# A change to a kernel

A Trainium2 kernel in raw Bass. Each change is traced through the code before it is run; then its result is given, and at the end why.

## The inputs

From the reference program:

~~~python
kernel_name = 'mk_xattn_seq_d1_seqx_r8_1af5b7'
_drawn_inputs = setup_inputs
def setup_inputs(seed: int=0):
    np.random.seed(seed)
    _w = jnp.asarray
    def _rec_inputs():
        import jax
        import jax.numpy as jnp
        _rk = jax.random.key(seed)
        x = -0.0002928 + 1 * jax.random.normal(jax.random.fold_in(_rk, 1), (16, 100, 128), jnp.float32)
        _lenS = 100 - jax.random.randint(jax.random.fold_in(_rk, 7), (16,), 0, max(1, 100 // 4) + 1, jnp.int32)
        _lenS2 = 1444 - jax.random.randint(jax.random.fold_in(_rk, 8), (16,), 0, max(1, 1444 // 4) + 1, jnp.int32)
        _ctx_1024P = jax.random.normal(jax.random.fold_in(_rk, 11), (16, 16, 128), jnp.float32)
        _ctx_1024c = jax.random.dirichlet(jax.random.fold_in(_rk, 511), 0.3 * jnp.ones((16,), jnp.float32), (16, 1444))
        _ctx_1024t = jnp.einsum('bsk,bkd->bsd', _ctx_1024c, _ctx_1024P)
        _ctx_1024t = _ctx_1024t * jax.lax.rsqrt(jnp.mean(jnp.square(_ctx_1024t)) + 1e-12) * 0.953939
        ctx_1024 = -1.39393e-06 + 0.999914 * (_ctx_1024t + 0.3 * jax.random.normal(jax.random.fold_in(_rk, 611), (16, 1444, 128), jnp.float32))
        return (x, ctx_1024)
    x, ctx_1024 = _rec_inputs()
    def _L0_xattn_setup():
        import jax, jax.numpy as jnp
        import numpy as np
        NUM_HEADS = 16
        NEG = jnp.float32(-2 ** 32 + 1)
        key = jax.random.key(seed)
        ks = jax.random.split(key, 6)
        B, S, D = (2, 256, 128)
        init = (2.0 / (D + D)) ** 0.5
        return {'queries': jax.random.normal(ks[0], (B, S, D), jnp.float32), 'keys': jax.random.normal(ks[1], (B, S, D), jnp.float32), 'values': jax.random.normal(ks[2], (B, S, D), jnp.float32), 'Wq': jax.random.normal(ks[3], (D, D), jnp.float32) * init, 'bq': jnp.zeros((D,), jnp.float32), 'Wk': jax.random.normal(ks[4], (D, D), jnp.float32) * init, 'bk': jnp.zeros((D,), jnp.float32), 'Wv': jax.random.normal(ks[5], (D, D), jnp.float32) * init, 'bv': jnp.zeros((D,), jnp.float32)}
    _L0_xattn_all = _L0_xattn_setup()
    _L0_xattn_in = {k: v for k, v in _L0_xattn_all.items() if k in ('Wq', 'bq', 'Wk', 'bk', 'Wv', 'bv')}
    del _L0_xattn_all
    return {'x': x, 'ctx_1024': ctx_1024, 'L0_xattn_Wq': _L0_xattn_in['Wq'], 'L0_xattn_bq': _L0_xattn_in['bq'], 'L0_xattn_Wk': _L0_xattn_in['Wk'], 'L0_xattn_bk': _L0_xattn_in['bk'], 'L0_xattn_Wv': _L0_xattn_in['Wv'], 'L0_xattn_bv': _L0_xattn_in['bv']}
def setup_inputs(seed=0):
    import zlib
    import numpy as np
    out = dict(_drawn_inputs(seed))
    spreads = {'L0_xattn_bq': (0.0, 0.8), 'L0_xattn_bk': (0.0, 2.0), 'L0_xattn_bv': (0.0, 0.1)}
    factors = {}
    for name, (base, spread) in spreads.items():
        noise = np.random.default_rng([zlib.crc32(name.encode()), seed]).standard_normal(out[name].shape)
        drawn = base * np.exp(spread * noise) if base else spread * noise
        out[name] = jnp.asarray(drawn.astype(out[name].dtype))
    for name, factor in factors.items():
        out[name] = (out[name] * factor).astype(out[name].dtype)
    return out
~~~

## The kernel

This version passes the check below. Parts that the changes do not touch are left out, as marked.

~~~python
from contextlib import ExitStack
import concourse.bass as bass
from concourse import mybir
F32 = mybir.dt.float32
F32R = mybir.dt.float32r
I32 = mybir.dt.int32
ALU = mybir.AluOpType
ACT = mybir.ActivationFunctionType
AX = mybir.AxisListType
P = 128
BANK = 512
SLOTS = 4
HEADS = 16
QUAD = 4
PAIR = 2
VCOLS = 32
TILE = 64
SCORE_SLOTS = 3
PROB_SLOTS = 6
LEAD = 3
BOUND_LIMIT = 60.0
DEN_FLOOR = 1e-30
WARM_UPS = 9
NEG = float(2 ** 32)
# ... lines 25 to 36 left out
):
    B, SQ, D = x.shape
    SK = ctxT.shape[2]
    DH = D // HEADS
    SCALE = 1.0 / DH ** 0.5
    KT = -(-SK // P)
    SKP = KT * P
    QUADS = HEADS // QUAD
    PAIRS = HEADS // PAIR
    HALVES = 2
    HALF_PAIRS = PAIRS // HALVES
    HALF_QUADS = QUADS // HALVES
    UNITS = KT * HALVES
    TILES = P // TILE
    TILE_HEADS = QUAD // TILES
    TCOLS = TILE_HEADS * SQ
    QCOLS = QUAD * SQ
    PCOLS = PAIR * SQ
    VW = D + 1
    VGROUP = 3
    VGROUPS = KT // VGROUP
    KCHUNKS = SKP // BANK
    QB = 4
    QGROUPS = B // QB
    assert D == P and DH * QUAD == 32 and VGROUP * VW <= BANK and HALF_PAIRS * VCOLS == P
    assert UNITS % SCORE_SLOTS == 0 and UNITS % PROB_SLOTS == 0 and B % 2 == 0 and B % QB == 0
    assert LEAD == SCORE_SLOTS and UNITS % LEAD == 0
    assert QB * SQ <= BANK and 2 * QB * SQ <= SK and QGROUPS <= QUADS and QCOLS <= BANK and HALVES * PCOLS <= BANK
    EARLY_UNITS = VGROUPS // HALF_QUADS
    CYCLE = LEAD
    CYCLES = UNITS // CYCLE
    Q_BANKS = (0, 5, 6, 7)
    K_BANKS = (1, 2, 3)
    V_BANKS = (0, 1, 2, 3)
    Q_SPREAD_BANK = 4
    K_SPREAD_BANKS = (4, 5, 6, 7)
    assert SLOTS * DH == 32 and TILES in (1, HALF_QUADS) and HALF_QUADS * QCOLS == HALF_PAIRS * PCOLS
    REPLICAS = SLOTS * QUADS
    Q_HIGH, Q_LOW, K_HIGH, K_LOW = range(4)
    ctx = ExitStack()
    with ctx:
        def sb(name, shape, dt=F32):
            return ctx.enter_context(nc.sbuf_tensor(name, shape, dt))
        def sem(name):
            return ctx.enter_context(nc.semaphore(name))
# ... lines 82 to 89 left out
        ident = sb("ident", [P, P])
# ... lines 91 to 105 left out
        keep = sb("keep", [P, KT])
        values = sb("values", [P, 2, KT, PAIRS, VCOLS])
        probs = sb("probs", [P, PROB_SLOTS, HALF_QUADS, QCOLS])
        o_sb = sb("o_sb", [P, HALVES * PCOLS])
        inv_den = sb("inv_den", [SQ, HALVES * PAIR, HALF_PAIRS])
        o_norm = sb("o_norm", [SQ, D])
        x_sb = sb("x_sb", [SQ, B, D])
        q_sum = sb("q_sum", [SQ, B])
        q_mask = sb("q_mask", [SQ, B])
# ... lines 115 to 124 left out
        g_mask = probs[:].rearrange("p a b c -> p (a b c)")[:, 0:SKP]
        g_scores = probs[:].rearrange("p a b c -> p (a b c)")[0:SQ, SKP:2 * SKP]
        g_probsT = values[:, 1].rearrange("p a b c -> p (a b c)")[:, 0:KT * P].rearrange("p (n q) -> p n q", q=P)
        g_query = o_sb[:, 0:SQ]
        g_out = o_norm
        g_stat = sb("g_stat", [SQ, 4])
        xT_sb = values[:, 1].rearrange("p a b c -> p (a b c)")[:, 0:B * SQ]
        q_high = k_parts[:, 1, 0:QGROUPS, 0:QB * SQ]
        q_low = k_parts[:, 1, 0:QGROUPS, QB * SQ:2 * QB * SQ]
        psum = ctx.enter_context(nc.psum_tensor("psum", [P, SCORE_SLOTS * HALF_QUADS + 2, BANK], F32))
        scores_ps = psum[:, 0:SCORE_SLOTS * HALF_QUADS, :].rearrange("p (a b) c -> p a b c", b=HALF_QUADS)
        o_ps = psum[:, SCORE_SLOTS * HALF_QUADS, :]
        work_ps = psum[:, SCORE_SLOTS * HALF_QUADS + 1, :]
        first_xT_loaded = sem("first_xT_loaded")
        xT_loaded = sem("xT_loaded")
        wq_loaded = sem("wq_loaded")
        bq_loaded = sem("bq_loaded")
# ... lines 142 to 147 left out
        pads_zeroed = sem("pads_zeroed")
# ... lines 149 to 161 left out
        first_k_selected = sem("first_k_selected")
        first_k_spread = sem("first_k_spread")
        q_replicated = sem("q_replicated")
        q_masked = sem("q_masked")
        first_projected = sem("first_projected")
        first_evacuated = sem("first_evacuated")
        work_filled = sem("work_filled")
        work_free = sem("work_free")
# ... lines 170 to 181 left out
        o_copied = sem("o_copied")
        den_read = sem("den_read")
        den_inverted = sem("den_inverted")
        o_half_normed = sem("o_half_normed")
        out_ready = sem("out_ready")
        out_stored = sem("out_stored")
        bound_made = sem("bound_made")
# ... lines 189 to 192 left out
        path_chosen = sem("path_chosen")
        g_loaded = sem("g_loaded")
# ... lines 195 to 207 left out
        g_out_made = sem("g_out_made")
        g_stored = sem("g_stored")
        FIRST_WORKS = KCHUNKS + VGROUPS + KCHUNKS
        WORKS = VGROUPS + 1 + KCHUNKS
        def works_before(b):
            if isinstance(b, int) and b == 0:
                return 0
            skipped = KCHUNKS if isinstance(b, int) and b == B - 1 else 0
            return FIRST_WORKS + WORKS * (b - 1) - skipped
        def pairs_loop(eng, first, last, body):
            with nc.Fori(0, (last - first) // 2, engines=[eng.engine], hint_back_edge=True) as i:
                for k in range(2):
                    body(first + k + 2 * i, (first + k) % 2)
        def general_path(eng, body, after=lambda: None):
            eng.wait_ge(path_chosen, 1)
            passed = eng.value_load(bounded[0:1, 0:1], min_val=0, max_val=B)
            with eng.If(passed < B):
                with nc.Fori(0, B, engines=[eng.engine]) as b:
                    body(b)
                after()
        def row(ap, b):
            return ap[b] if isinstance(b, int) else ap[bass.ds(b, 1)].rearrange("a p n -> (a p) n")
        def x_rows(b):
            return x_sb[:, b, :] if isinstance(b, int) else x_sb[:, bass.ds(b, 1), :].rearrange("q a d -> q (a d)")
        block = ctx.enter_context(nc.Block())
        @block.sync
        def _(sp):
            def load_keys(b, parity):
                sp.dma_start(keyT[:, parity, 0:SK], row(ctxT, b)).then_inc(key_loaded[parity], 16)
            def replicate(parity, source, slots):
                for t in range(QUADS):
                    for s in slots:
                        sp.dma_start(k_parts[s:P:SLOTS, parity, t, 0:SK].bitcast(F32),
                                     source[t:P:QUADS, :].bitcast(F32)).then_inc(k_replicated, 16)
            def spread_keys(b, parity):
                sp.wait_ge(k_high_ready, b + 1)
                replicate(parity, k_high, (0, 2))
                sp.wait_ge(k_low_ready, b + 1)
                replicate(parity, k_low, (1, 3))
            def store(b):
                sp.wait_ge(out_ready, b + 1)
                sp.dma_start(row(out, b), x_rows(b)).then_inc(out_stored, 16)
            sp.dma_start(wk_sb[:], Wk).then_inc(wk_loaded, 16)
            for c in range(KCHUNKS):
                end = min((c + 1) * BANK, SK)
# ... lines 253 to 258 left out
            for ready, count, source, slots in ((q_relued, 2 * QGROUPS, q_high, (0, 1)), (q_split, 3, q_low, (2, 3))):
                sp.wait_ge(ready, count)
                for t in range(QUADS):
                    for n in slots:
                        sp.dma_start(
                            query_rep[n:P:SLOTS, t, :].rearrange("p (g n) -> p g n", n=QB * SQ).bitcast(F32),
                            source[t:P:QUADS].bitcast(F32)).then_inc(q_replicated, 16)
            sp.wait_ge(first_evacuated, KCHUNKS + VGROUPS)
            load_keys(2, 0)
            sp.wait_ge(first_q_selected, 1)
            sp.wait_ge(q_replicated, 16 * REPLICAS)
            spread_keys(1, 1)
            sp.wait_ge(work_filled, KCHUNKS + VGROUPS)
            load_keys(3, 1)
            sp.wait_ge(scores_ready, UNITS)
            spread_keys(2, 0)
            def batch(b, parity, load=True, spread=True):
                if load:
                    sp.wait_ge(work_filled, works_before(b) + VGROUPS)
                    load_keys(b + 3, 1 - parity)
                if spread:
                    sp.wait_ge(scores_ready, UNITS * (b + 1))
                    spread_keys(b + 2, parity)
                store(b - 1)
            pairs_loop(sp, 1, B - 3, batch)
            batch(B - 3, (B - 3) % 2, load=False)
            store(B - 3)
            store(B - 2)
            store(B - 1)
            sp.wait_ge(out_stored, 16 * B)
            def general(b):
                sp.dma_start(x_rows(b), row(x, b)).then_inc(g_loaded, 16)
                sp.dma_start(keyT[:, 0, 0:SK], row(ctxT, b)).then_inc(g_loaded, 16)
                sp.wait_ge(g_out_made, b + 1)
                sp.dma_start(row(out, b), g_out[:]).then_inc(g_stored, 16)
            general_path(sp, general, lambda: sp.wait_ge(g_stored, 16 * B))
        @block.gpsimd
        def _(pool):
            selected = selectors[:].bitcast(F32)
            nc.gpsimd.memset(selected, 0.0).then_inc(selecting, 1)
            pool.wait_ge(selecting, 1)
            for kind, copies in ((Q_HIGH, slice(0, 2)), (Q_LOW, slice(2, 4)),
# ... lines 301 to 319 left out
            pool.wait_ge(ident_ready, 2)
            nc.gpsimd.memset(values[:, 0, :, :, PAIR * DH + 1:], 0.0).then_inc(values_zeroed, 1)
            nc.gpsimd.memset(k_parts[:, :, :, SK:SKP].bitcast(F32), 0.0).then_inc(pads_zeroed, 1)
            pool.wait_ge(q_projected, QGROUPS)
            nc.gpsimd.memset(values[:, 1, :, :, PAIR * DH + 1:], 0.0).then_inc(values_zeroed, 1)
        @block.scalar
        def _(act):
# ... lines 327 to 358 left out
            def batch(b, parity):
                for u in range(UNITS):
                    act.wait_ge(scores_ready, UNITS * b + u + 1)
                    if not isinstance(b, int) or b > 0 or u >= PROB_SLOTS:
                        act.wait_ge(pv_done, UNITS * b + u + 1 - PROB_SLOTS)
                    nc.scalar.activation(probs[:, u % PROB_SLOTS], scores_ps[:, u % SCORE_SLOTS, :, 0:QCOLS],
                                         ACT.Exp, scale=SCALE).then_inc(probs_ready, 1)
# ... lines 366 to 368 left out
            def general(b):
                with nc.Fori(0, HEADS, engines=[act.engine]) as h:
                    n = b * HEADS + h
                    act.wait_ge(g_masked, 4 * n + 4)
                    nc.scalar.activation(g_scores[:, 0:SK], g_scores[:, 0:SK], ACT.Exp, bias=g_stat[:, 1:2],
                                         accum_out=g_stat[:, 2:3]).then_inc(g_exped, 1)
            general_path(act, general)
        @block.tensor
        def _(pe):
            def work(index):
                if not isinstance(index, int) or index > 0:
                    pe.wait_ge(work_free, index)
# ... lines 381 to 389 left out
                    mm = nc.tensor.matmul(bank[m:m + VCOLS, n * VW:(n + 1) * VW],
                                          keyT[:, parity, at + m:at + m + VCOLS], wv_sb[:], start=True, stop=True)
                return mm
            def transpose_outputs():
                for n in range(HALVES * PAIR):
                    mm = nc.tensor.transpose(work_ps[0:SQ, n * P:(n + 1) * P], o_sb[:, n * SQ:(n + 1) * SQ],
                                             ident[:])
                return mm
            def prepare(b, parity, k, index):
                if k == 0:
                    pe.wait_ge(key_loaded[parity], 8 * (b - parity) + 16 * parity)
                work(index)
                if k < KCHUNKS:
                    mm = project_keys(work_ps, parity, k)
                else:
                    for n in range(VGROUP):
                        mm = project_values(work_ps, parity, k - KCHUNKS, n)
                mm.then_inc(work_filled, 1)
# ... lines 408 to 428 left out
            def value_products(b, parity, u):
                kt, half = divmod(u, HALVES)
                if u == 0:
                    pe.wait_ge(v_ready, (KT + 1) * (b + 1))
                    if not isinstance(b, int) or b > 0:
                        pe.wait_ge(o_copied, b)
                pe.wait_ge(probs_ready, UNITS * b + u + 1)
                for c in range(HALF_PAIRS):
                    n, tile = divmod(c, TILES)
                    mm = nc.tensor.matmul(
                        o_ps[c * VCOLS:(c + 1) * VCOLS, half * PCOLS:(half + 1) * PCOLS],
                        values[:, parity, kt, half * HALF_PAIRS + c, :],
                        probs[:, u % PROB_SLOTS, tile, n * PCOLS:(n + 1) * PCOLS],
                        start=(u == 0), stop=(kt == KT - 1), skip_group_check=True)
                mm.then_inc(pv_done, 1)
            NEXT, AFTER = 1, 2
            OUTPUTS = (-1, 0)
            KEYS = tuple((c, AFTER) for c in range(KCHUNKS))
            VALUES = tuple((KCHUNKS + g, NEXT) for g in range(VGROUPS))
            SIDE_WORK = tuple((step,) for step in VALUES + KEYS + (OUTPUTS,))
            FIRST_SIDE_WORK = (((0, NEXT), (1, NEXT)), ((2, NEXT),), *((step,) for step in VALUES), KEYS[0:2], KEYS[2:])
            LAST_SIDE_WORK = ((), (OUTPUTS,)) + ((),) * (CYCLES - 2)
            assert CYCLES == len(SIDE_WORK) == len(FIRST_SIDE_WORK) == len(LAST_SIDE_WORK)
            def batch(b, parity, first=False, last=False, keys=True):
                used = works_before(b)
                side = FIRST_SIDE_WORK if first else LAST_SIDE_WORK if last else SIDE_WORK
                def next_scores(u):
                    if u < UNITS:
                        scores(b, parity, u)
                    elif not last:
                        scores(b + 1, 1 - parity, u - UNITS)
                def side_work(step):
                    nonlocal used
                    k, ahead = step
                    if step == OUTPUTS:
                        work(used)
                        pe.wait_ge(o_copied, b)
                        transpose_outputs().then_inc(work_filled, 1)
                        used = used + 1
                    elif keys or ahead == NEXT:
                        prepare(b + ahead, (parity + ahead) % 2, k, used)
                        used = used + 1
                for cycle in range(CYCLES):
                    units = range(cycle * CYCLE, (cycle + 1) * CYCLE)
                    for step in side[cycle][:-1]:
                        side_work(step)
                    for u in units:
                        next_scores(u + LEAD)
                    for step in side[cycle][-1:]:
                        side_work(step)
                    if last and cycle == CYCLES // 2:
                        check_batches(used)
                    if last and cycle == CYCLES // 2 + 1:
                        count_batches()
                    for u in units:
                        value_products(b, parity, u)
                return used
# ... lines 486 to 558 left out
            batch(B - 3, (B - 3) % 2)
            batch(B - 2, (B - 2) % 2, keys=False)
            used = batch(B - 1, 1, last=True)
            pe.wait_ge(path_chosen, 1)
            pe.wait_ge(o_copied, B)
            transpose_outputs().then_inc(work_filled, 1)
            def general(b):
                pe.wait_ge(g_loaded, 32 * (b + 1))
                for c in range(KCHUNKS):
                    nc.tensor.matmul(psum[:, c, :], wk_mixed[:], keyT[:, 0, c * BANK:(c + 1) * BANK],
                                     start=True, stop=True)
                    nc.tensor.matmul(psum[:, KCHUNKS + c, :], ones[:], keyT[:, 0, c * BANK:(c + 1) * BANK],
                                     start=True, stop=True).then_inc(g_projected, 1)
                pe.wait_ge(g_keys_made, 3 * (b + 1))
                for kt in range(KT):
                    c, n = divmod(kt, BANK // P)
                    nc.tensor.matmul(psum[:, c, n * P:(n + 1) * P], keyT[:, 0, kt * P:(kt + 1) * P],
                                     wv_sb[:, 0:D], start=True, stop=True).then_inc(g_values_projected, 1)
                with nc.Fori(0, HEADS, engines=[pe.engine]) as h:
                    n = b * HEADS + h
                    pe.wait_ge(g_prepared, 2 * (b + 1))
                    pe.wait_ge(g_query_made, n + 1)
                    for c in range(KCHUNKS):
                        mm = nc.tensor.matmul(psum[0:SQ, c, :], g_query, g_keys[:, c * BANK:(c + 1) * BANK],
                                              start=True, stop=True)
                    mm.then_inc(g_scored, 1)
                    pe.wait_ge(g_exped, n + 1)
                    for kt in range(KT):
                        c, m = divmod(kt, BANK // P)
                        mm = nc.tensor.transpose(psum[:, KCHUNKS + c, m * P:m * P + SQ],
                                                 g_scores[:, kt * P:(kt + 1) * P], ident[0:SQ, 0:SQ])
                    mm.then_inc(g_transposed, 1)
                    pe.wait_ge(g_copied, n + 1)
                    for kt in range(KT):
                        mm = nc.tensor.matmul(work_ps[0:SQ, 0:DH], g_probsT[:, kt, 0:SQ],
                                              g_values[:, kt, bass.ds(h * DH, DH)],
                                              start=(kt == 0), stop=(kt == KT - 1))
                    mm.then_inc(g_summed, 1)
            general_path(pe, general)
        @block.vector
        def _(dve):
            v = nc.vector
            def read_keys(b, c, index, before=True):
                end = min((c + 1) * BANK, SK)
                filled, free, bank = (work_filled, work_free, work_ps) if before else \
                    (first_projected, first_evacuated, psum[:, K_BANKS[c], :])
                if c == 0 and before:
                    dve.wait_ge(k_high_ready, b)
                    dve.wait_ge(k_cent_ready, b)
                dve.wait_ge(filled, index + 1)
                v.tensor_scalar(k_raw[:, c * BANK:end], bank[:, 0:end - c * BANK], bk_sb[:], None,
                                ALU.add, ALU.max, accum_out=k_chunk_max[:, c:c + 1]).then_inc(free, 1)
# ... lines 611 to 623 left out
            def bound_scores(b, parity):
                at = slice(b, b + 1) if isinstance(b, int) else bass.ds(b, 1)
                v.tensor_tensor(bound_terms[:, at], k_max[:, parity:parity + 1], q_max[:, at], ALU.mult
                                ).then_inc(bound_made, 1)
            def finish_values(b, parity, g, index, before=True):
                rows = slice(g * VGROUP, (g + 1) * VGROUP)
                filled, free, bank = (work_filled, work_free, work_ps) if before else \
                    (first_projected, first_evacuated, psum[:, V_BANKS[g], :])
                dve.wait_ge(filled, index + 1)
                work = bank[:, 0:VGROUP * VW].rearrange("p (n w) -> p n w", w=VW)
                v.tensor_scalar(keep[:, rows], work[:, :, D], 0.0, None, ALU.not_equal).then_inc(keep_ready, 1)
                v.tensor_tensor(v_biased[:, g % 2], work[:, :, 0:D],
                                bv_sb[:].unsqueeze(1).to_broadcast([P, VGROUP, D]), ALU.add
                                ).then_inc(free, 1)
                dve.wait_ge(keep_ready, VGROUPS * b + g + 1)
                dve.wait_ge(free, index + 1)
                for n in range(VGROUP):
                    kt = g * VGROUP + n
                    v.tensor_scalar(values[:, parity, kt, :, 0:PAIR * DH],
                                    v_biased[:, g % 2, n].rearrange("p (a w) -> p a w", w=PAIR * DH),
                                    0.0, keep[:, kt:kt + 1], ALU.max, ALU.mult).then_inc(v_ready, 1)
            def finish_keep(b, parity):
                v.tensor_copy(values[:, parity, :, :, PAIR * DH],
                              keep[:].unsqueeze(2).to_broadcast([P, KT, PAIRS])).then_inc(v_ready, 1)
                at = slice(b, b + 1) if isinstance(b, int) else bass.ds(b, 1)
                v.tensor_reduce(kept_keys[:, at], keep[:], AX.X, ALU.add).then_inc(kept_counted, 1)
            def spread_queries(b, parity):
                src = query_rep[:, :, b * SQ:(b + 1) * SQ] if isinstance(b, int) else \
                    query_rep[:, :, bass.ds(b * SQ, SQ)]
                for t in range(QUADS):
                    ins = v.tensor_tensor(
                        query_bd[:, parity, t, :].rearrange("p (h q) -> p h q", h=TILE_HEADS),
                        src[:, t].bitcast(F32).unsqueeze(1).to_broadcast([P, TILE_HEADS, SQ]),
                        blockmask[:].unsqueeze(2).to_broadcast([P, TILE_HEADS, SQ]), ALU.mult)
                ins.then_inc(qbd_ready, 1)
            def copy_outputs(b):
                dve.wait_ge(pv_done, UNITS * (b + 1))
                v.tensor_copy(o_sb[:], o_ps[:, 0:HALVES * PCOLS]).then_inc(o_copied, 1)
            def finish_outputs(b, index):
                dve.wait_ge(work_filled, index + 1)
                t = work_ps[0:SQ, :].rearrange("q (rj c w) -> q rj c w", c=HALF_PAIRS, w=VCOLS)
                v.tensor_scalar(inv_den[:], t[:, :, :, PAIR * DH], DEN_FLOOR, None, ALU.max).then_inc(den_read, 1)
                dve.wait_ge(den_read, b + 1)
                v.reciprocal(inv_den[:], inv_den[:]).then_inc(den_inverted, 1)
                dve.wait_ge(den_inverted, b + 1)
                o = o_norm[:].rearrange("q (r c j d) -> q r c j d", r=HALVES, c=HALF_PAIRS, j=PAIR)
                t = work_ps[0:SQ, :].rearrange("q (r j c w) -> q r j c w", r=HALVES, j=PAIR, w=VCOLS)
                i = inv_den[:].rearrange("q (r j) c -> q r j c", j=PAIR)
                for j, done in ((0, o_half_normed), (1, work_free)):
                    v.tensor_tensor(o[:, :, :, j, :], t[:, :, j, :, j * DH:(j + 1) * DH],
                                    i[:, :, j, :].unsqueeze(3).to_broadcast([SQ, HALVES, HALF_PAIRS, DH]),
                                    ALU.mult).then_inc(done, 1)
                dve.wait_ge(o_half_normed, b + 1)
                dve.wait_ge(work_free, index + 1)
                at = slice(b, b + 1) if isinstance(b, int) else bass.ds(b, 1)
                v.scalar_tensor_tensor(out=x_rows(b), in0=o_norm[:], scalar=q_mask[:, at], in1=x_rows(b),
                                       op0=ALU.mult, op1=ALU.add).then_inc(out_ready, 1)
            def split_keys(b, parity, used):
                max_keys(b, parity, used)
                if isinstance(b, int) and b == 1:
                    dve.wait_ge(first_k_selected, KCHUNKS * QUADS)
                else:
                    dve.wait_ge(k_replicated, 16 * REPLICAS * (b - 1))
                center_keys(k_high, parity, k_high_ready)
                center_keys(k_cent, parity, k_cent_ready)
            def finish_keys(b):
                dve.wait_ge(k_high_ready, b + 1)
                dve.wait_ge(k_cent_ready, b + 1)
                low_keys(k_low_ready)
            def first_batch():
# ... lines 694 to 700 left out
                dve.wait_ge(mask_step, 1 + QUAD)
                dve.wait_ge(q_replicated, 16 * REPLICAS)
                spread_queries(1, 1)
                for g in range(1, VGROUPS):
                    finish_values(1, 1, g, used + g)
                finish_keep(1, 1)
                max_queries()
                bound_scores(0, 0)
                bound_scores(1, 1)
                mask_queries()
                used = used + VGROUPS
                for c in range(KCHUNKS):
                    read_keys(2, c, used + c)
                split_keys(2, 0, used + KCHUNKS)
            def batch(b, parity, last=False, keys=True):
                used = works_before(b)
                copy_outputs(b - 1)
                if last:
                    finish_outputs(b - 1, used)
                    return used + 1
                finish_keys(b + 1)
                for g in range(VGROUPS):
                    finish_values(b + 1, 1 - parity, g, used + g)
                    if g == 0:
                        spread_queries(b + 1, 1 - parity)
                finish_keep(b + 1, 1 - parity)
                bound_scores(b + 1, 1 - parity)
                used = used + VGROUPS
                if keys:
                    for c in range(KCHUNKS):
                        read_keys(b + 2, c, used + c)
                    used = used + KCHUNKS
                    split_keys(b + 2, parity, used)
                finish_outputs(b - 1, used)
            def mask_queries():
                dve.wait_ge(x_loaded, 16)
                v.tensor_reduce(q_sum[:], x_sb[:], AX.X, ALU.add).then_inc(q_masked, 1)
                dve.wait_ge(q_masked, 2)
                v.tensor_scalar(q_mask[:], q_sum[:], 0.0, None, ALU.not_equal).then_inc(q_masked, 1)
                dve.wait_ge(q_masked, 3)
            def max_queries():
                v.tensor_reduce(q_max[:], queryT[:].rearrange("p (b q) -> p b q", b=B), AX.X, ALU.max
                                ).then_inc(q_masked, 1)
                dve.wait_ge(q_masked, 1)
            def low_queries(groups, at):
                relued = queryT[:].rearrange("p (g n) -> p g n", n=QB * SQ)
                v.tensor_tensor(q_low[:, groups, at], relued[:, groups, at], q_high[:, groups, at].bitcast(F32),
                                ALU.subtract).then_inc(q_split, 1)
            def mix_columns(target, source, done):
                v.tensor_copy(target[:].rearrange("d (i t) -> d i t", t=QUADS),
                              source[:].rearrange("d (t i) -> d i t", t=QUADS)).then_inc(done, 1)
# ... lines 752 to 781 left out
            pairs_loop(dve, 1, B - 3, batch)
            batch(B - 3, (B - 3) % 2)
            batch(B - 2, (B - 2) % 2, keys=False)
            used = batch(B - 1, 1, last=True)
            dve.wait_ge(checks_summed, 1)
            v.tensor_reduce(batch_checks[:, 0:1], work_ps[0:B, 0:HEADS], AX.X, ALU.max).then_inc(check_step, 1)
            v.tensor_scalar(batch_checks[:, 2:3], work_ps[0:B, HEADS:HEADS + 1], 0.5, None, ALU.is_ge
                            ).then_inc(check_step, 1)
# ... lines 790 to 794 left out
                            ).then_inc(check_step, 1)
            dve.wait_ge(checks_summed, 2)
            v.tensor_copy(bounded[:], work_ps[0:1, 0:1]).then_inc(path_chosen, 1)
            copy_outputs(B - 1)
            finish_outputs(B - 1, used)
            def flat(ap, parts=P):
                return ap.rearrange("p (c n) -> p c n", n=BANK)
            def general(b):
                at = bass.ds(b, 1)
                dve.wait_ge(g_projected, KCHUNKS * (b + 1))
                v.tensor_scalar(flat(g_keys[:]), psum[:, 0:KCHUNKS, :], bk_sb[:], 0.0, ALU.add, ALU.max
                                ).then_inc(g_keys_made, 1)
                v.tensor_scalar(flat(g_keep[:]), psum[:, KCHUNKS:2 * KCHUNKS, :], 0.0, None, ALU.not_equal
                                ).then_inc(g_keys_made, 1)
                dve.wait_ge(g_keys_made, 3 * b + 2)
                v.tensor_scalar(g_mask, g_keep[:], -1.0, NEG, ALU.add, ALU.mult).then_inc(g_keys_made, 1)
                dve.wait_ge(g_values_projected, KT * (b + 1))
                for c in range(KCHUNKS):
                    n = BANK // P
                    ins = v.tensor_tensor(g_values[:, c * n:(c + 1) * n, :],
                                          psum[:, c, :].rearrange("p (n w) -> p n w", w=D),
                                          bv_sb[:].unsqueeze(1).to_broadcast([P, n, D]), ALU.add)
                ins.then_inc(g_prepared, 1)
                dve.wait_ge(g_prepared, 2 * b + 1)
                v.tensor_scalar(g_values, g_values, 0.0, None, ALU.max).then_inc(g_prepared, 1)
                with nc.Fori(0, HEADS, engines=[dve.engine]) as h:
                    n = b * HEADS + h
                    dve.wait_ge(g_keys_made, 3 * (b + 1))
                    v.tensor_scalar(g_query, queryT[:, bass.ds(b * SQ, SQ)], head_sum[:, bass.ds(h, 1)], None,
                                    ALU.mult).then_inc(g_query_made, 1)
                    dve.wait_ge(g_scored, n + 1)
                    v.scalar_tensor_tensor(out=flat(g_scores, SQ), in0=psum[0:SQ, 0:KCHUNKS, :], scalar=SCALE,
                                           in1=flat(g_keep[0:SQ, :]), op0=ALU.mult, op1=ALU.mult
                                           ).then_inc(g_masked, 1)
                    dve.wait_ge(g_masked, 4 * n + 1)
                    v.tensor_tensor(g_scores, g_scores, g_mask[0:SQ], ALU.add).then_inc(g_masked, 1)
                    dve.wait_ge(g_masked, 4 * n + 2)
                    v.tensor_reduce(g_stat[:, 0:1], g_scores[:, 0:SK], AX.X, ALU.max).then_inc(g_masked, 1)
                    dve.wait_ge(g_masked, 4 * n + 3)
                    v.memset(g_scores[:, SK:SKP], 0.0)
                    v.tensor_scalar(g_stat[:, 1:2], g_stat[:, 0:1], -1.0, None, ALU.mult).then_inc(g_masked, 1)
                    dve.wait_ge(g_exped, n + 1)
                    v.reciprocal(g_stat[:, 3:4], g_stat[:, 2:3]).then_inc(g_inverted, 1)
                    dve.wait_ge(g_transposed, n + 1)
                    for c in range(KCHUNKS):
                        m = BANK // P
                        ins = v.tensor_copy(g_probsT[:, c * m:(c + 1) * m, 0:SQ],
                                            psum[:, KCHUNKS + c, :].rearrange("p (n q) -> p n q", q=P)[:, :, 0:SQ])
                    ins.then_inc(g_copied, 1)
                    dve.wait_ge(g_summed, n + 1)
                    dve.wait_ge(g_inverted, n + 1)
                    v.tensor_scalar(g_out[:, bass.ds(h * DH, DH)], work_ps[0:SQ, 0:DH], g_stat[:, 3:4], None,
                                    ALU.mult).then_inc(g_head_done, 1)
                dve.wait_ge(g_head_done, HEADS * (b + 1))
                v.scalar_tensor_tensor(out=g_out[:], in0=g_out[:], scalar=q_mask[:, at],
                                       in1=x_rows(b),
                                       op0=ALU.mult, op1=ALU.add).then_inc(g_out_made, 1)
                dve.wait_ge(g_stored, 16 * (b + 1))
            general_path(dve, general)
def kernel(**inputs):
# ... lines 855 to 870 left out
    args = [nc.dram_tensor(f"in_{name}", value.shape, mybir.dt.from_np(value.dtype), kind="ExternalInput").ap()
            for name, value in arrays.items()]
    args.append(nc.dram_tensor("out", a["x"].shape, F32, kind="ExternalOutput").ap())
# ... lines 874 to 877 left out
~~~

## The check

Each version is built for the chip and then run in the instruction-level simulator with its race detector on. The run must end, and the outputs must be finite and agree with the reference within bounds. A version can fail by a data race, a semaphore race, a deadlock, NaN or inf, wrong values, a read of memory that it has not written, or a refusal by the build. The simulator fills memory that was never written with NaN and refuses most reads of bytes that still belong to an earlier tile.

## Change 1, to the kernel above

~~~diff
--- before.py
+++ after.py
@@ -62,6 +62,9 @@
     assert UNITS % SCORE_SLOTS == 0 and UNITS % PROB_SLOTS == 0 and B % 2 == 0 and B % QB == 0
     assert LEAD == SCORE_SLOTS and UNITS % LEAD == 0
     assert QB * SQ <= BANK and 2 * QB * SQ <= SK and QGROUPS <= QUADS and QCOLS <= BANK and HALVES * PCOLS <= BANK
+    SPANS = 4
+    SPAN = SQ // SPANS
+    assert SPANS * SPAN == SQ and SPAN <= 32 and HALVES * PAIR * SPANS * 32 == BANK and VCOLS == 32
     EARLY_UNITS = VGROUPS // HALF_QUADS
     CYCLE = LEAD
     CYCLES = UNITS // CYCLE
@@ -106,9 +109,11 @@
         keep = sb("keep", [P, KT])
         values = sb("values", [P, 2, KT, PAIRS, VCOLS])
         probs = sb("probs", [P, PROB_SLOTS, HALF_QUADS, QCOLS])
-        o_sb = sb("o_sb", [P, HALVES * PCOLS])
-        inv_den = sb("inv_den", [SQ, HALVES * PAIR, HALF_PAIRS])
-        o_norm = sb("o_norm", [SQ, D])
+        turned = sb("turned", [P, HALVES, PAIR, SPANS, VCOLS])
+        inv_den = sb("inv_den", [P, HALVES, PAIR, SPANS])
+        o_norm = sb("o_norm", [P, HALVES, SPANS, PAIR * DH])
+        residual = sb("residual", [P, 2, HALVES, SPANS, PAIR * DH])
+        row_mask = sb("row_mask", [P, SPANS, B])
         x_sb = sb("x_sb", [SQ, B, D])
         q_sum = sb("q_sum", [SQ, B])
         q_mask = sb("q_mask", [SQ, B])
@@ -125,8 +130,8 @@
         g_mask = probs[:].rearrange("p a b c -> p (a b c)")[:, 0:SKP]
         g_scores = probs[:].rearrange("p a b c -> p (a b c)")[0:SQ, SKP:2 * SKP]
         g_probsT = values[:, 1].rearrange("p a b c -> p (a b c)")[:, 0:KT * P].rearrange("p (n q) -> p n q", q=P)
-        g_query = o_sb[:, 0:SQ]
-        g_out = o_norm
+        g_query = turned[:].rearrange("p h j g w -> p (h j g w)")[:, 0:SQ]
+        g_out = o_norm[0:SQ].rearrange("q h g e -> q (h g e)")
         g_stat = sb("g_stat", [SQ, 4])
         xT_sb = values[:, 1].rearrange("p a b c -> p (a b c)")[:, 0:B * SQ]
         q_high = k_parts[:, 1, 0:QGROUPS, 0:QB * SQ]
@@ -135,6 +140,7 @@
         scores_ps = psum[:, 0:SCORE_SLOTS * HALF_QUADS, :].rearrange("p (a b) c -> p a b c", b=HALF_QUADS)
         o_ps = psum[:, SCORE_SLOTS * HALF_QUADS, :]
         work_ps = psum[:, SCORE_SLOTS * HALF_QUADS + 1, :]
+        o_spans = o_ps.rearrange("p (h j g r) -> p h j g r", h=HALVES, j=PAIR, g=SPANS)
         first_xT_loaded = sem("first_xT_loaded")
         xT_loaded = sem("xT_loaded")
         wq_loaded = sem("wq_loaded")
@@ -162,7 +168,11 @@
         first_k_selected = sem("first_k_selected")
         first_k_spread = sem("first_k_spread")
         q_replicated = sem("q_replicated")
+        q_summed = sem("q_summed")
         q_masked = sem("q_masked")
+        q_maxed = sem("q_maxed")
+        rows_masked = sem("rows_masked")
+        residual_loaded = sem("residual_loaded")
         first_projected = sem("first_projected")
         first_evacuated = sem("first_evacuated")
         work_filled = sem("work_filled")
@@ -182,6 +192,7 @@
         o_copied = sem("o_copied")
         den_read = sem("den_read")
         den_inverted = sem("den_inverted")
+        den_masked = sem("den_masked")
         o_half_normed = sem("o_half_normed")
         out_ready = sem("out_ready")
         out_stored = sem("out_stored")
@@ -208,7 +219,7 @@
         g_out_made = sem("g_out_made")
         g_stored = sem("g_stored")
         FIRST_WORKS = KCHUNKS + VGROUPS + KCHUNKS
-        WORKS = VGROUPS + 1 + KCHUNKS
+        WORKS = VGROUPS + KCHUNKS
         def works_before(b):
             if isinstance(b, int) and b == 0:
                 return 0
@@ -244,9 +255,25 @@
                 replicate(parity, k_high, (0, 2))
                 sp.wait_ge(k_low_ready, b + 1)
                 replicate(parity, k_low, (1, 3))
-            def store(b):
+            def by_spans(ap, b, c):
+                return row(ap, b).rearrange("(g r) (h c e) -> c r h g e", r=SPAN, h=HALVES, e=PAIR * DH)[c]
+            def load_residual(b, parity):
+                for c in range(HALF_PAIRS):
+                    at = c * VCOLS
+                    sp.dma_start(residual[at:at + SPAN, parity], by_spans(x, b, c)).then_inc(residual_loaded, 16)
+            def store(b, parity):
                 sp.wait_ge(out_ready, b + 1)
-                sp.dma_start(row(out, b), x_rows(b)).then_inc(out_stored, 16)
+                for c in range(HALF_PAIRS):
+                    at = c * VCOLS
+                    sp.dma_start(by_spans(out, b, c), residual[at:at + SPAN, parity]).then_inc(out_stored, 16)
+            def spread_masks():
+                sp.wait_ge(q_masked, 1)
+                sp.wait_ge(pads_zeroed, 4)
+                for c in range(HALF_PAIRS):
+                    for g in range(SPANS):
+                        at = c * VCOLS
+                        sp.dma_start(row_mask[at:at + SPAN, g, :], q_mask[g * SPAN:(g + 1) * SPAN, :]
+                                     ).then_inc(rows_masked, 16)
             sp.dma_start(wk_sb[:], Wk).then_inc(wk_loaded, 16)
             for c in range(KCHUNKS):
                 end = min((c + 1) * BANK, SK)
@@ -268,29 +295,33 @@
             sp.wait_ge(first_q_selected, 1)
             sp.wait_ge(q_replicated, 16 * REPLICAS)
             spread_keys(1, 1)
+            spread_masks()
+            load_residual(0, 0)
+            load_residual(1, 1)
             sp.wait_ge(work_filled, KCHUNKS + VGROUPS)
             load_keys(3, 1)
             sp.wait_ge(scores_ready, UNITS)
             spread_keys(2, 0)
             def batch(b, parity, load=True, spread=True):
+                store(b - 1, 1 - parity)
                 if load:
                     sp.wait_ge(work_filled, works_before(b) + VGROUPS)
                     load_keys(b + 3, 1 - parity)
+                sp.wait_ge(out_stored, 16 * HALF_PAIRS * b)
+                load_residual(b + 1, 1 - parity)
                 if spread:
                     sp.wait_ge(scores_ready, UNITS * (b + 1))
                     spread_keys(b + 2, parity)
-                store(b - 1)
             pairs_loop(sp, 1, B - 3, batch)
             batch(B - 3, (B - 3) % 2, load=False)
-            store(B - 3)
-            store(B - 2)
-            store(B - 1)
-            sp.wait_ge(out_stored, 16 * B)
+            batch(B - 2, (B - 2) % 2, load=False, spread=False)
+            store(B - 2, B % 2)
+            store(B - 1, 1 - B % 2)
+            sp.wait_ge(out_stored, 16 * HALF_PAIRS * B)
             def general(b):
-                sp.dma_start(x_rows(b), row(x, b)).then_inc(g_loaded, 16)
                 sp.dma_start(keyT[:, 0, 0:SK], row(ctxT, b)).then_inc(g_loaded, 16)
                 sp.wait_ge(g_out_made, b + 1)
-                sp.dma_start(row(out, b), g_out[:]).then_inc(g_stored, 16)
+                sp.dma_start(row(out, b), g_out).then_inc(g_stored, 16)
             general_path(sp, general, lambda: sp.wait_ge(g_stored, 16 * B))
         @block.gpsimd
         def _(pool):
@@ -320,6 +351,8 @@
             pool.wait_ge(ident_ready, 2)
             nc.gpsimd.memset(values[:, 0, :, :, PAIR * DH + 1:], 0.0).then_inc(values_zeroed, 1)
             nc.gpsimd.memset(k_parts[:, :, :, SK:SKP].bitcast(F32), 0.0).then_inc(pads_zeroed, 1)
+            nc.gpsimd.memset(residual[:], 0.0)
+            nc.gpsimd.memset(row_mask[:], 0.0).then_inc(pads_zeroed, 1)
             pool.wait_ge(q_projected, QGROUPS)
             nc.gpsimd.memset(values[:, 1, :, :, PAIR * DH + 1:], 0.0).then_inc(values_zeroed, 1)
         @block.scalar
@@ -390,11 +423,6 @@
                     mm = nc.tensor.matmul(bank[m:m + VCOLS, n * VW:(n + 1) * VW],
                                           keyT[:, parity, at + m:at + m + VCOLS], wv_sb[:], start=True, stop=True)
                 return mm
-            def transpose_outputs():
-                for n in range(HALVES * PAIR):
-                    mm = nc.tensor.transpose(work_ps[0:SQ, n * P:(n + 1) * P], o_sb[:, n * SQ:(n + 1) * SQ],
-                                             ident[:])
-                return mm
             def prepare(b, parity, k, index):
                 if k == 0:
                     pe.wait_ge(key_loaded[parity], 8 * (b - parity) + 16 * parity)
@@ -436,18 +464,18 @@
                 for c in range(HALF_PAIRS):
                     n, tile = divmod(c, TILES)
                     mm = nc.tensor.matmul(
-                        o_ps[c * VCOLS:(c + 1) * VCOLS, half * PCOLS:(half + 1) * PCOLS],
+                        o_spans[c * VCOLS:(c + 1) * VCOLS, half, :, :, 0:SPAN],
                         values[:, parity, kt, half * HALF_PAIRS + c, :],
-                        probs[:, u % PROB_SLOTS, tile, n * PCOLS:(n + 1) * PCOLS],
+                        probs[:, u % PROB_SLOTS, tile, n * PCOLS:(n + 1) * PCOLS].rearrange(
+                            "p (j g r) -> p j g r", j=PAIR, r=SPAN),
                         start=(u == 0), stop=(kt == KT - 1), skip_group_check=True)
                 mm.then_inc(pv_done, 1)
             NEXT, AFTER = 1, 2
-            OUTPUTS = (-1, 0)
             KEYS = tuple((c, AFTER) for c in range(KCHUNKS))
             VALUES = tuple((KCHUNKS + g, NEXT) for g in range(VGROUPS))
-            SIDE_WORK = tuple((step,) for step in VALUES + KEYS + (OUTPUTS,))
+            SIDE_WORK = tuple((step,) for step in VALUES + KEYS) + ((),)
             FIRST_SIDE_WORK = (((0, NEXT), (1, NEXT)), ((2, NEXT),), *((step,) for step in VALUES), KEYS[0:2], KEYS[2:])
-            LAST_SIDE_WORK = ((), (OUTPUTS,)) + ((),) * (CYCLES - 2)
+            LAST_SIDE_WORK = ((),) * CYCLES
             assert CYCLES == len(SIDE_WORK) == len(FIRST_SIDE_WORK) == len(LAST_SIDE_WORK)
             def batch(b, parity, first=False, last=False, keys=True):
                 used = works_before(b)
@@ -460,12 +488,7 @@
                 def side_work(step):
                     nonlocal used
                     k, ahead = step
-                    if step == OUTPUTS:
-                        work(used)
-                        pe.wait_ge(o_copied, b)
-                        transpose_outputs().then_inc(work_filled, 1)
-                        used = used + 1
-                    elif keys or ahead == NEXT:
+                    if keys or ahead == NEXT:
                         prepare(b + ahead, (parity + ahead) % 2, k, used)
                         used = used + 1
                 for cycle in range(CYCLES):
@@ -559,11 +582,8 @@
             batch(B - 3, (B - 3) % 2)
             batch(B - 2, (B - 2) % 2, keys=False)
             used = batch(B - 1, 1, last=True)
-            pe.wait_ge(path_chosen, 1)
-            pe.wait_ge(o_copied, B)
-            transpose_outputs().then_inc(work_filled, 1)
             def general(b):
-                pe.wait_ge(g_loaded, 32 * (b + 1))
+                pe.wait_ge(g_loaded, 16 * (b + 1))
                 for c in range(KCHUNKS):
                     nc.tensor.matmul(psum[:, c, :], wk_mixed[:], keyT[:, 0, c * BANK:(c + 1) * BANK],
                                      start=True, stop=True)
@@ -656,28 +676,27 @@
                         src[:, t].bitcast(F32).unsqueeze(1).to_broadcast([P, TILE_HEADS, SQ]),
                         blockmask[:].unsqueeze(2).to_broadcast([P, TILE_HEADS, SQ]), ALU.mult)
                 ins.then_inc(qbd_ready, 1)
-            def copy_outputs(b):
+            def turn_outputs(b):
                 dve.wait_ge(pv_done, UNITS * (b + 1))
-                v.tensor_copy(o_sb[:], o_ps[:, 0:HALVES * PCOLS]).then_inc(o_copied, 1)
-            def finish_outputs(b, index):
-                dve.wait_ge(work_filled, index + 1)
-                t = work_ps[0:SQ, :].rearrange("q (rj c w) -> q rj c w", c=HALF_PAIRS, w=VCOLS)
-                v.tensor_scalar(inv_den[:], t[:, :, :, PAIR * DH], DEN_FLOOR, None, ALU.max).then_inc(den_read, 1)
+                v.transpose(turned[:].rearrange("p h j g w -> p (h j g w)"), o_ps).then_inc(o_copied, 1)
+            def finish_outputs(b, parity):
+                at = slice(b, b + 1) if isinstance(b, int) else bass.ds(b, 1)
+                dve.wait_ge(o_copied, b + 1)
+                v.tensor_scalar(inv_den[:], turned[:, :, :, :, PAIR * DH], DEN_FLOOR, None, ALU.max).then_inc(den_read, 1)
                 dve.wait_ge(den_read, b + 1)
                 v.reciprocal(inv_den[:], inv_den[:]).then_inc(den_inverted, 1)
                 dve.wait_ge(den_inverted, b + 1)
-                o = o_norm[:].rearrange("q (r c j d) -> q r c j d", r=HALVES, c=HALF_PAIRS, j=PAIR)
-                t = work_ps[0:SQ, :].rearrange("q (r j c w) -> q r j c w", r=HALVES, j=PAIR, w=VCOLS)
-                i = inv_den[:].rearrange("q (r j) c -> q r j c", j=PAIR)
-                for j, done in ((0, o_half_normed), (1, work_free)):
-                    v.tensor_tensor(o[:, :, :, j, :], t[:, :, j, :, j * DH:(j + 1) * DH],
-                                    i[:, :, j, :].unsqueeze(3).to_broadcast([SQ, HALVES, HALF_PAIRS, DH]),
-                                    ALU.mult).then_inc(done, 1)
-                dve.wait_ge(o_half_normed, b + 1)
-                dve.wait_ge(work_free, index + 1)
-                at = slice(b, b + 1) if isinstance(b, int) else bass.ds(b, 1)
-                v.scalar_tensor_tensor(out=x_rows(b), in0=o_norm[:], scalar=q_mask[:, at], in1=x_rows(b),
-                                       op0=ALU.mult, op1=ALU.add).then_inc(out_ready, 1)
+                i = inv_den[:].rearrange("p h j g -> p (h j) g")
+                v.tensor_tensor(i, i, row_mask[:, :, at].rearrange("p g a -> p (g a)").unsqueeze(1).to_broadcast(
+                    [P, HALVES * PAIR, SPANS]), ALU.mult).then_inc(den_masked, 1)
+                dve.wait_ge(den_masked, b + 1)
+                for j in range(PAIR):
+                    v.tensor_tensor(o_norm[:, :, :, j * DH:(j + 1) * DH], turned[:, :, j, :, j * DH:(j + 1) * DH],
+                                    inv_den[:, :, j].unsqueeze(3).to_broadcast([P, HALVES, SPANS, DH]),
+                                    ALU.mult).then_inc(o_half_normed, 1)
+                dve.wait_ge(o_half_normed, PAIR * (b + 1))
+                dve.wait_ge(residual_loaded, 16 * HALF_PAIRS * (b + 1))
+                v.tensor_tensor(residual[:, parity], residual[:, parity], o_norm[:], ALU.add).then_inc(out_ready, 1)
             def split_keys(b, parity, used):
                 max_keys(b, parity, used)
                 if isinstance(b, int) and b == 1:
@@ -701,23 +720,24 @@
                 dve.wait_ge(mask_step, 1 + QUAD)
                 dve.wait_ge(q_replicated, 16 * REPLICAS)
                 spread_queries(1, 1)
+                mask_queries()
                 for g in range(1, VGROUPS):
                     finish_values(1, 1, g, used + g)
                 finish_keep(1, 1)
                 max_queries()
                 bound_scores(0, 0)
                 bound_scores(1, 1)
-                mask_queries()
                 used = used + VGROUPS
                 for c in range(KCHUNKS):
                     read_keys(2, c, used + c)
                 split_keys(2, 0, used + KCHUNKS)
+                dve.wait_ge(rows_masked, 16 * HALF_PAIRS * SPANS)
             def batch(b, parity, last=False, keys=True):
                 used = works_before(b)
-                copy_outputs(b - 1)
+                turn_outputs(b - 1)
+                finish_outputs(b - 1, 1 - parity)
                 if last:
-                    finish_outputs(b - 1, used)
-                    return used + 1
+                    return
                 finish_keys(b + 1)
                 for g in range(VGROUPS):
                     finish_values(b + 1, 1 - parity, g, used + g)
@@ -729,19 +749,16 @@
                 if keys:
                     for c in range(KCHUNKS):
                         read_keys(b + 2, c, used + c)
-                    used = used + KCHUNKS
-                    split_keys(b + 2, parity, used)
-                finish_outputs(b - 1, used)
+                    split_keys(b + 2, parity, used + KCHUNKS)
             def mask_queries():
                 dve.wait_ge(x_loaded, 16)
-                v.tensor_reduce(q_sum[:], x_sb[:], AX.X, ALU.add).then_inc(q_masked, 1)
-                dve.wait_ge(q_masked, 2)
+                v.tensor_reduce(q_sum[:], x_sb[:], AX.X, ALU.add).then_inc(q_summed, 1)
+                dve.wait_ge(q_summed, 1)
                 v.tensor_scalar(q_mask[:], q_sum[:], 0.0, None, ALU.not_equal).then_inc(q_masked, 1)
-                dve.wait_ge(q_masked, 3)
             def max_queries():
                 v.tensor_reduce(q_max[:], queryT[:].rearrange("p (b q) -> p b q", b=B), AX.X, ALU.max
-                                ).then_inc(q_masked, 1)
-                dve.wait_ge(q_masked, 1)
+                                ).then_inc(q_maxed, 1)
+                dve.wait_ge(q_maxed, 1)
             def low_queries(groups, at):
                 relued = queryT[:].rearrange("p (g n) -> p g n", n=QB * SQ)
                 v.tensor_tensor(q_low[:, groups, at], relued[:, groups, at], q_high[:, groups, at].bitcast(F32),
@@ -782,7 +799,7 @@
             pairs_loop(dve, 1, B - 3, batch)
             batch(B - 3, (B - 3) % 2)
             batch(B - 2, (B - 2) % 2, keys=False)
-            used = batch(B - 1, 1, last=True)
+            batch(B - 1, 1, last=True)
             dve.wait_ge(checks_summed, 1)
             v.tensor_reduce(batch_checks[:, 0:1], work_ps[0:B, 0:HEADS], AX.X, ALU.max).then_inc(check_step, 1)
             v.tensor_scalar(batch_checks[:, 2:3], work_ps[0:B, HEADS:HEADS + 1], 0.5, None, ALU.is_ge
@@ -795,8 +812,8 @@
                             ).then_inc(check_step, 1)
             dve.wait_ge(checks_summed, 2)
             v.tensor_copy(bounded[:], work_ps[0:1, 0:1]).then_inc(path_chosen, 1)
-            copy_outputs(B - 1)
-            finish_outputs(B - 1, used)
+            turn_outputs(B - 1)
+            finish_outputs(B - 1, 1)
             def flat(ap, parts=P):
                 return ap.rearrange("p (c n) -> p c n", n=BANK)
             def general(b):
@@ -846,7 +863,7 @@
                     v.tensor_scalar(g_out[:, bass.ds(h * DH, DH)], work_ps[0:SQ, 0:DH], g_stat[:, 3:4], None,
                                     ALU.mult).then_inc(g_head_done, 1)
                 dve.wait_ge(g_head_done, HEADS * (b + 1))
-                v.scalar_tensor_tensor(out=g_out[:], in0=g_out[:], scalar=q_mask[:, at],
+                v.scalar_tensor_tensor(out=g_out, in0=g_out, scalar=q_mask[:, at],
                                        in1=x_rows(b),
                                        op0=ALU.mult, op1=ALU.add).then_inc(g_out_made, 1)
                 dve.wait_ge(g_stored, 16 * (b + 1))
~~~

### Trace

1. The diff, in order.
- Constants: SPANS=4, SPAN=25, with asserts 4·25=100, 25≤32, 2·2·4·32=512.
- SBUF: `o_sb` becomes `turned`. `inv_den` and `o_norm` are reshaped. `residual` (two parities) and `row_mask` are new. `g_query` and `g_out` are re-aliased.
- PSUM: `o_spans` is a view of bank 6.
- Semaphores: `q_summed`, `q_maxed`, `rows_masked`, `residual_loaded`, `den_masked`. WORKS drops from 8 to 7.
- sync: `load_residual`, the four-part `store`, `spread_masks`, reordered batches.
- gpsimd: two memsets, one increment of `pads_zeroed`.
- tensor: the output transposes go, and the value products write spans.
- vector: `turn_outputs`, a new `finish_outputs`, moved mask code, changed general aliases.

2. Shapes of the value products. KT=12, UNITS=24, DH=8, PCOLS=200. `o_spans[c*32:(c+1)*32, half, :, :, 0:SPAN]` is [32,2,4,25], or 200 columns. The right operand is 200 columns viewed as (2,4,25). They match, and half 1 starts at column 256 in the same bank. `start=(u == 0)` covers four different quadrants. It clears the whole bank's bits there, so u=1 finds clear bits and overwrites, as the Trainium skill's PSUM page states. Closed.

3. Is the vector transpose correct? Input block k, column r, partition 32c+w goes to partition 32c+r, free position 32k+w. That is `turned[32c+r, h, j, g, w]`. The denominator is w=16 and the values of head j are w=j·8..j·8+7. The DRAM view `(g r) (h c e) -> c r h g e` selects the row 25g+r and the column 64h+16c+e. The old order was (r c j d), the same. Values agree.

4. Columns 25..31 of every span are read by the transpose but not written by the value products. Are they ever written? Bank 6 is in `Q_BANKS` and `K_SPREAD_BANKS`; the key spread has chunks of 512, 512 and 420 columns. The writers `select` and `project_queries` are left out, so full coverage is not shown, though a 512-column chunk in bank 6 would cover it. Stale finite data lands on partitions 32c+25..31, where `row_mask` and `residual` were zeroed. There 1/max(x,1e-30) ≤ 1e30, times 0 is 0, and nothing from these rows is stored. No fault follows from printed lines.

5. Work counts. Batch 0 makes 10 works and batches 1 to 13 make 7 each. `works_before(14)` is 10+7·13=101, and batch 14 with `keys=False` makes 4, giving 105. `works_before(15)` is 10+7·14−3=105. The vector side increments `work_free` once per value group or key chunk, also 7. SIDE_WORK is 4+3+1 empty = 8 = CYCLES. `check_batches` is left out but receives 105, the right next index.

6. Masks. `mask_queries` gives `q_masked` 1 after waiting on `q_summed`. SP waits for 1, and for `pads_zeroed` 4. Some of the other increments of `pads_zeroed` are in omitted lines, so the total cannot be formed. The unsignalled `residual` memset precedes the `row_mask` memset on every Q7 core, so completion of the latter on all eight covers it. `spread_masks` makes 16 DMAs, and vector waits 16·4·4=256, the full total. No partial wait, hence closed.

7. Does SP wait on something that needs a later SP action? It stands after `spread_keys(1, 1)`, and vector reaches `mask_queries` after waits on replicated queries, already issued. Later `store(0,0)` needs `out_ready` 1, which needs residual 0, already issued. In batch 1 SP waits `out_stored` 64 before `load_residual(2,0)`. Last: batch 14 loads 15, then stores 14 and 15. No cycle shows in printed lines.

8. Vector ordering. The chain `o_copied`, `den_read`, `den_inverted`, `den_masked`, `o_half_normed` (2 per batch) covers each same-engine read after write. PE waits `o_copied` ≥ b before restarting bank 6. `turned` is rewritten only after the two normalising reads were waited for. Closed.

9. Residual loads: what does each wait identify? `load_residual` issues four DMAs, each `.then_inc(residual_loaded, 16)`. SP issues `load_residual(0, 0)` and `load_residual(1, 1)` back to back, with no wait between. Up to 128 increments may be in flight. Vector in batch 1 runs `finish_outputs(0, 0)` with `wait_ge(residual_loaded, 64)`. Can batch 1's DMAs supply part of the 64? The Trainium skill's DMA page says completion is not FIFO per issuing engine, and that two in-flight DMAs sharing a semaphore let the later one's early increments fill the count. So 48 from batch 0 and 16 from batch 1 meet the wait while a quadrant of `residual[:,0]` has not landed.

10. Does some other line close it? `out_stored` comes after the add. `rows_masked` concerns the mask DMAs issued before the residual loads. `k_replicated` waits concern earlier or other DMAs. `work_filled` and `scores_ready` do not depend on residual data. None proves the batch 0 loads complete.

11. Middle trip, b=5. SP waits `out_stored` 320, meaning store 4 is done, then issues load 6. Load 5 was issued in trip 4 and nothing on SP waits on `residual_loaded`. Vector's `finish_outputs(5, 1)` waits 384, which load 6 may help to fill. The last pair, 14 and 15, is alike: load 15 can be out when 960 is awaited. By contrast `key_loaded` is split by parity, and each `k_replicated` total is awaited before the next spread is enabled.

12. `out_stored` differs. Store b is issued after the wait for 64·b in trip b and after `out_ready`, so 64·b is the whole total outstanding. The final wait is 1024 = 64·16. Closed.

13. General path: `g_loaded` is now one DMA of 16 per batch, matched by 16·(b+1). `g_out` aliases `o_norm[0:100]` flattened to 128 columns. `x_sb` is now left unmodified, so the added residual is right.

14. Weighing. Values, counts and addressing hold on printed lines; stale columns and the omitted `pads_zeroed` total stay minor. The fault found is the shared `residual_loaded`: a wait for 64 reachable by increments of two batches' loads, present from the first `finish_outputs`. The underlying read of `residual` would also be an unordered access, but the ambiguous wait is what exposes it. The forecast is a semaphore race, met at batch 0's residual wait.

Verdict before the run: it fails with a semaphore race (chance of passing: 27 in 100).

### Result

The version failed with a semaphore race.

~~~text
SemaphoreRace: DVE (I-3413) waits for semaphore $134 residual_loaded >= 64, which can be met by SP (I-118) (incremented it to 16), SP (I-119) (incremented it to 32), SP (I-120) (incremented it to 48), SP (I-121) (incremented it to 64) and also by SP (I-122) (incremented it to 80), SP (I-123) (incremented it to 96), SP (I-124) (incremented it to 112), SP (I-125) (incremented it to 128): on hardware the wait may pass after either.
~~~

## Trying a fix

Step 9 found it: the DVE wait for 64 on `residual_loaded` is batch 0's; SP I-118 to I-121 are likely `load_residual(0, 0)`, raising it to 64, and I-122 to I-125 `load_residual(1, 1)`, raising it to 128. Each parity needs its own semaphore and count.

~~~diff
--- before.py
+++ after.py
@@ -173,5 +173,5 @@
         q_maxed = sem("q_maxed")
         rows_masked = sem("rows_masked")
-        residual_loaded = sem("residual_loaded")
+        residual_loaded = (sem("residual_loaded_even"), sem("residual_loaded_odd"))
         first_projected = sem("first_projected")
         first_evacuated = sem("first_evacuated")
@@ -261,5 +261,5 @@
                 for c in range(HALF_PAIRS):
                     at = c * VCOLS
-                    sp.dma_start(residual[at:at + SPAN, parity], by_spans(x, b, c)).then_inc(residual_loaded, 16)
+                    sp.dma_start(residual[at:at + SPAN, parity], by_spans(x, b, c)).then_inc(residual_loaded[parity], 16)
             def store(b, parity):
                 sp.wait_ge(out_ready, b + 1)
@@ -696,5 +696,5 @@
                                     ALU.mult).then_inc(o_half_normed, 1)
                 dve.wait_ge(o_half_normed, PAIR * (b + 1))
-                dve.wait_ge(residual_loaded, 16 * HALF_PAIRS * (b + 1))
+                dve.wait_ge(residual_loaded[parity], 8 * HALF_PAIRS * (b - parity + 2))
                 v.tensor_tensor(residual[:, parity], residual[:, parity], o_norm[:], ALU.add).then_inc(out_ready, 1)
             def split_keys(b, parity, used):
~~~

Batches 0 and 1 each await 64 on their own semaphore, and batches 14 and 15 await 512. Load b+2 follows store b, which follows `out_ready` and thus the wait on load b, so same-parity increments cannot help it. The cost is one more semaphore. Remaining risks are the left-out increments of `pads_zeroed` and columns 25 to 31 of each span, which the transpose reads and which earlier writes to bank 6 must cover. Chance of passing: 80 in 100.

The patched version passed the check.

The run confirms that parity semaphores and counts clear the message. The lines that set the `pads_zeroed` total and the coverage of columns 25 to 31 are left out, so the pass shows only that neither fails this check, and the patched version was not run on a chip. The patch cures the fault: both prefetches stay in flight, and it gives up one semaphore and no overlap. No other place to mend shows: `out_stored` waits for its whole outstanding total.

## Why change 1 failed

The rule is in the Trainium skill's DMA page: in-flight DMAs that share a semaphore can fill each other's count. By that page, 25 slow rows on the SBUF side allow at most k = 5, so at least 11 increments per DMA arrive at once, at least 88 for eight DMAs, with no data landed (not run). The add could take zeros, so a chip can be harmed. Before the change, `x_sb` held x after the wait on `x_loaded`.

The trace in hindsight. The forecast of a semaphore race was right. Steps 9 to 11 decided it, and they hold. The stale span columns of step 4 and the `pads_zeroed` total of step 6 rested on left-out lines. The patched version keeps both, so they do not fail this check; nothing about the chip follows from that. No second fault showed.

To carry over. When a change adds DMA prefetch into double buffers, count how many loads sharing one semaphore can be in flight at each wait. If a later load can supply the awaited count, the wait does not identify the earlier data, as the `residual` loads show.
